# Final RMS norm: sum of squares moved from the Vector engine to the Scalar engine, with epsilon carried in a spare column of `srows`

A Trainium2 kernel in raw Bass, reviewed for correctness before it was run.

## The reference

~~~python
import numpy as np
import jax
import jax.numpy as jnp
def _softmax(x, axis=-1):
    return jax.nn.softmax(x, axis=axis)
def _gelu(x):
    return jax.nn.gelu(x, approximate=True)
def _silu(x):
    return jax.nn.silu(x)
def _sigmoid(x):
    return jax.nn.sigmoid(x)
def _layernorm(x, axis=-1, eps=1e-05):
    m = jnp.mean(x, axis=axis, keepdims=True)
    v = jnp.var(x, axis=axis, keepdims=True)
    return (x - m) / jnp.sqrt(v + eps)
def _scatter_add(tgt, idx, src, axis=0):
    return tgt.at[idx].add(src)
def _segment_sum(src, seg, n):
    return jax.ops.segment_sum(src, seg, n)
kernel_name = 'mk_flamingo_gated_d1_seqx_r4_59b707'
def setup_inputs(seed: int=0):
    np.random.seed(seed)
    _w = jnp.asarray
    def _rec_inputs():
        import jax
        import jax.numpy as jnp
        _rk = jax.random.key(seed)
        x = -0.0002928 + 1 * jax.random.normal(jax.random.fold_in(_rk, 1), (4, 512, 256), jnp.float32)
        _lenS = 512 - jax.random.randint(jax.random.fold_in(_rk, 7), (4,), 0, max(1, 512 // 4) + 1, jnp.int32)
        _lenS2 = 512 - jax.random.randint(jax.random.fold_in(_rk, 8), (4,), 0, max(1, 512 // 4) + 1, jnp.int32)
        _ctx_1024P = jax.random.normal(jax.random.fold_in(_rk, 11), (4, 16, 256), jnp.float32)
        _ctx_1024c = jax.random.dirichlet(jax.random.fold_in(_rk, 511), 0.3 * jnp.ones((16,), jnp.float32), (4, 512))
        _ctx_1024t = jnp.einsum('bsk,bkd->bsd', _ctx_1024c, _ctx_1024P)
        _ctx_1024t = _ctx_1024t * jax.lax.rsqrt(jnp.mean(jnp.square(_ctx_1024t)) + 1e-12) * 0.953939
        ctx_1024 = -1.39393e-06 + 0.999914 * (_ctx_1024t + 0.3 * jax.random.normal(jax.random.fold_in(_rk, 611), (4, 512, 256), jnp.float32))
        _g = jax.random.normal(jax.random.fold_in(_rk, 9001), (2, 1), jnp.float32)
        _g = jnp.sign(_g) * jnp.maximum(jnp.abs(_g), 1.0) + (_g == 0) * 1.0
        g_xattn = _g[0]
        g_ffn = _g[1]
        return (x, ctx_1024, g_xattn, g_ffn)
    x, ctx_1024, g_xattn, g_ffn = _rec_inputs()
    def _L0_xattn_setup():
        import jax, jax.numpy as jnp
        import numpy as np
        D_MODEL = 256
        NUM_HEADS = 16
        D_HEAD = D_MODEL // NUM_HEADS
        key = jax.random.key(seed)
        ks = jax.random.split(key, 9)
        B, L, E = (2, 512, D_MODEL)
        bound = 1.0 / np.sqrt(E)
        inp = {'query': jax.random.normal(ks[0], (B, L, E), dtype=jnp.float32), 'key': jax.random.normal(ks[1], (B, L, E), dtype=jnp.float32), 'value': jax.random.normal(ks[2], (B, L, E), dtype=jnp.float32), 'wq': jax.random.uniform(ks[3], (E, E), jnp.float32, -bound, bound), 'bq': jax.random.uniform(ks[4], (E,), jnp.float32, -bound, bound), 'wk': jax.random.uniform(ks[5], (E, E), jnp.float32, -bound, bound), 'bk': jax.random.uniform(ks[6], (E,), jnp.float32, -bound, bound), 'wv': jax.random.uniform(ks[7], (E, E), jnp.float32, -bound, bound), 'bv': jax.random.uniform(ks[8], (E,), jnp.float32, -bound, bound)}
        return inp
    _L0_xattn_all = _L0_xattn_setup()
    _L0_xattn_in = {k: v for k, v in _L0_xattn_all.items() if k in ('wq', 'bq', 'wk', 'bk', 'wv', 'bv')}
    del _L0_xattn_all
    def _L0_ffn_setup():
        import jax, jax.numpy as jnp
        import numpy as np
        D = 256
        H = 16
        DH = D // H
        DC = D // 4
        HID = 512
        G = 2
        EPG = 4
        E = G * EPG
        TOPK = 2
        EPS = 1e-06
        B, T = (2, 512)
        def _rope_sincos(t, dh):
            inv_freq = 1.0 / 10000.0 ** (jnp.arange(0, dh, 2, dtype=jnp.float32) / dh)
            ang = jnp.arange(t, dtype=jnp.float32)[:, None] * inv_freq[None, :]
            return (jnp.sin(ang), jnp.cos(ang))
        def _apply_rope(x, sin, cos):
            x1 = x[..., ::2]
            x2 = x[..., 1::2]
            r = jnp.stack([x1 * cos - x2 * sin, x1 * sin + x2 * cos], axis=-1)
            return r.reshape(x.shape)
        def _swiglu(x):
            a, b = jnp.split(x, 2, axis=-1)
            return jax.nn.silu(a) * b
        def _rmsnorm(x, w):
            return x * jax.lax.rsqrt(jnp.mean(x * x, axis=-1, keepdims=True) + EPS) * w
        key = jax.random.key(seed)
        ks = jax.random.split(key, 14)
        s = 0.02
        return {'src': jax.random.normal(ks[0], (B, T, D), jnp.float32), 'Wq': jax.random.normal(ks[1], (D, D), jnp.float32) * s, 'Wk_c': jax.random.normal(ks[2], (D, DC), jnp.float32) * s, 'Wv_c': jax.random.normal(ks[3], (D, DC), jnp.float32) * s, 'Wk': jax.random.normal(ks[4], (DC, D), jnp.float32) * s, 'Wv': jax.random.normal(ks[5], (DC, D), jnp.float32) * s, 'Wo': jax.random.normal(ks[6], (D, D), jnp.float32) * s, 'W_shared_in': jax.random.normal(ks[7], (D, 2 * HID), jnp.float32) * s, 'W_shared_out': jax.random.normal(ks[8], (HID, D), jnp.float32) * s, 'W1_shared': jax.random.normal(ks[9], (D, 2 * HID), jnp.float32) * s, 'W2_experts': jax.random.normal(ks[10], (E, HID, D), jnp.float32) * s, 'Wg_gate': jax.random.normal(ks[11], (D, G), jnp.float32) * s, 'We_gate': jax.random.normal(ks[12], (D, E), jnp.float32) * s, 'group_bias': jnp.zeros((G,), jnp.float32), 'expert_bias': jnp.zeros((E,), jnp.float32), 'norm1_w': jnp.ones((D,), jnp.float32), 'norm2_w': jnp.ones((D,), jnp.float32)}
    _L0_ffn_all = _L0_ffn_setup()
    _L0_ffn_in = {k: v for k, v in _L0_ffn_all.items() if k in ('Wq', 'Wk_c', 'Wv_c', 'Wk', 'Wv', 'Wo', 'W_shared_in', 'W_shared_out', 'W1_shared', 'W2_experts', 'Wg_gate', 'We_gate', 'group_bias', 'expert_bias', 'norm1_w', 'norm2_w')}
    del _L0_ffn_all
    return {'x': x, 'ctx_1024': ctx_1024, 'g_xattn': g_xattn, 'g_ffn': g_ffn, 'L0_xattn_wq': _L0_xattn_in['wq'], 'L0_xattn_bq': _L0_xattn_in['bq'], 'L0_xattn_wk': _L0_xattn_in['wk'], 'L0_xattn_bk': _L0_xattn_in['bk'], 'L0_xattn_wv': _L0_xattn_in['wv'], 'L0_xattn_bv': _L0_xattn_in['bv'], 'L0_ffn_Wq': _L0_ffn_in['Wq'], 'L0_ffn_Wk_c': _L0_ffn_in['Wk_c'], 'L0_ffn_Wv_c': _L0_ffn_in['Wv_c'], 'L0_ffn_Wk': _L0_ffn_in['Wk'], 'L0_ffn_Wv': _L0_ffn_in['Wv'], 'L0_ffn_Wo': _L0_ffn_in['Wo'], 'L0_ffn_W_shared_in': _L0_ffn_in['W_shared_in'], 'L0_ffn_W_shared_out': _L0_ffn_in['W_shared_out'], 'L0_ffn_W1_shared': _L0_ffn_in['W1_shared'], 'L0_ffn_W2_experts': _L0_ffn_in['W2_experts'], 'L0_ffn_Wg_gate': _L0_ffn_in['Wg_gate'], 'L0_ffn_We_gate': _L0_ffn_in['We_gate'], 'L0_ffn_group_bias': _L0_ffn_in['group_bias'], 'L0_ffn_expert_bias': _L0_ffn_in['expert_bias'], 'L0_ffn_norm1_w': _L0_ffn_in['norm1_w'], 'L0_ffn_norm2_w': _L0_ffn_in['norm2_w']}
def reference(x, ctx_1024, g_xattn, g_ffn, L0_xattn_wq, L0_xattn_bq, L0_xattn_wk, L0_xattn_bk, L0_xattn_wv, L0_xattn_bv, L0_ffn_Wq, L0_ffn_Wk_c, L0_ffn_Wv_c, L0_ffn_Wk, L0_ffn_Wv, L0_ffn_Wo, L0_ffn_W_shared_in, L0_ffn_W_shared_out, L0_ffn_W1_shared, L0_ffn_W2_experts, L0_ffn_Wg_gate, L0_ffn_We_gate, L0_ffn_group_bias, L0_ffn_expert_bias, L0_ffn_norm1_w, L0_ffn_norm2_w):
    import jax
    import jax.numpy as jnp
    def _L0_xattn_ref(query, key, value, wq, bq, wk, bk, wv, bv):
        import jax, jax.numpy as jnp
        import numpy as np
        D_MODEL = 256
        NUM_HEADS = 16
        D_HEAD = D_MODEL // NUM_HEADS
        B, L, E = query.shape
        H, Dh = (NUM_HEADS, D_HEAD)
        scale = Dh ** 0.5
        q = (query @ wq.T + bq).reshape(B, L, H, Dh).transpose(0, 2, 1, 3)
        k = (key @ wk.T + bk).reshape(B, L, H, Dh).transpose(0, 2, 1, 3)
        v = (value @ wv.T + bv).reshape(B, L, H, Dh).transpose(0, 2, 1, 3)
        scores = jnp.einsum('bhld,bhsd->bhls', q, k) / scale
        attn = jax.nn.softmax(scores, axis=-1)
        out = jnp.einsum('bhls,bhsd->bhld', attn, v)
        return out.transpose(0, 2, 1, 3).reshape(B, L, E)
    def _L0_ffn_ref(src, Wq, Wk_c, Wv_c, Wk, Wv, Wo, W_shared_in, W_shared_out, W1_shared, W2_experts, Wg_gate, We_gate, group_bias, expert_bias, norm1_w, norm2_w):
        import jax, jax.numpy as jnp
        import numpy as np
        D = 256
        H = 16
        DH = D // H
        DC = D // 4
        HID = 512
        G = 2
        EPG = 4
        E = G * EPG
        TOPK = 2
        EPS = 1e-06
        B, T = (2, 512)
        def _rope_sincos(t, dh):
            inv_freq = 1.0 / 10000.0 ** (jnp.arange(0, dh, 2, dtype=jnp.float32) / dh)
            ang = jnp.arange(t, dtype=jnp.float32)[:, None] * inv_freq[None, :]
            return (jnp.sin(ang), jnp.cos(ang))
        def _apply_rope(x, sin, cos):
            x1 = x[..., ::2]
            x2 = x[..., 1::2]
            r = jnp.stack([x1 * cos - x2 * sin, x1 * sin + x2 * cos], axis=-1)
            return r.reshape(x.shape)
        def _swiglu(x):
            a, b = jnp.split(x, 2, axis=-1)
            return jax.nn.silu(a) * b
        def _rmsnorm(x, w):
            return x * jax.lax.rsqrt(jnp.mean(x * x, axis=-1, keepdims=True) + EPS) * w
        Bb, Tt, C = src.shape
        q = (src @ Wq).reshape(Bb, Tt, H, DH).transpose(0, 2, 1, 3)
        k = (src @ Wk_c @ Wk).reshape(Bb, Tt, H, DH).transpose(0, 2, 1, 3)
        v = (src @ Wv_c @ Wv).reshape(Bb, Tt, H, DH).transpose(0, 2, 1, 3)
        sin, cos = _rope_sincos(Tt, DH)
        q = _apply_rope(q, sin, cos)
        k = _apply_rope(k, sin, cos)
        attn = jnp.einsum('bhqd,bhkd->bhqk', q, k) / np.sqrt(DH).astype(np.float32)
        attn = jax.nn.softmax(attn, axis=-1)
        sa = jnp.einsum('bhqk,bhkd->bhqd', attn, v)
        sa = sa.transpose(0, 2, 1, 3).reshape(Bb, Tt, C) @ Wo
        x = _rmsnorm(src + sa, norm1_w)
        S = Bb * Tt
        flat = x.reshape(S, C)
        shared = _swiglu(flat @ W_shared_in) @ W_shared_out
        g_probs = jax.nn.softmax(flat @ Wg_gate + group_bias, -1)
        g_idx = jnp.argmax(g_probs, axis=-1)
        e_logits = flat @ We_gate + expert_bias
        e_group = jnp.arange(E) // EPG
        in_group = e_group[None, :] == g_idx[:, None]
        e_probs = jax.nn.softmax(jnp.where(in_group, e_logits, -jnp.inf), -1)
        g_prob = jnp.take_along_axis(g_probs, g_idx[:, None], axis=1)
        p_expert = e_probs * g_prob
        topv, topi = jax.lax.top_k(p_expert, TOPK)
        w = jnp.zeros((S, E), flat.dtype).at[jnp.arange(S)[:, None], topi].set(topv)
        h = _swiglu(flat @ W1_shared)
        routed = jnp.zeros_like(shared)
        for e in range(E):
            routed = routed + h @ W2_experts[e] * w[:, e:e + 1]
        out = x + (shared + routed).reshape(Bb, Tt, C)
        return _rmsnorm(out, norm2_w)
    x = x + jnp.tanh(g_xattn[0]) * _L0_xattn_ref(_layernorm(x, axis=-1), ctx_1024, ctx_1024, L0_xattn_wq, L0_xattn_bq, L0_xattn_wk, L0_xattn_bk, L0_xattn_wv, L0_xattn_bv)
    x = x + jnp.tanh(g_ffn[0]) * _L0_ffn_ref(_layernorm(x, axis=-1), L0_ffn_Wq, L0_ffn_Wk_c, L0_ffn_Wv_c, L0_ffn_Wk, L0_ffn_Wv, L0_ffn_Wo, L0_ffn_W_shared_in, L0_ffn_W_shared_out, L0_ffn_W1_shared, L0_ffn_W2_experts, L0_ffn_Wg_gate, L0_ffn_We_gate, L0_ffn_group_bias, L0_ffn_expert_bias, L0_ffn_norm1_w, L0_ffn_norm2_w)
    return x
_drawn_inputs = setup_inputs
def setup_inputs(seed=0):
    import zlib
    import numpy as np
    out = dict(_drawn_inputs(seed))
    spreads = {'L0_ffn_group_bias': (0.0, 2.0),
     'L0_ffn_expert_bias': (0.0, 2.0),
     'L0_ffn_norm1_w': (1.0, 0.2),
     'L0_ffn_norm2_w': (1.0, 0.2)}
    factors = {'L0_xattn_bq': 8.0,
     'L0_xattn_bk': 200.0,
     'L0_ffn_Wq': 8.0,
     'L0_ffn_Wk_c': 8.0,
     'L0_ffn_Wv_c': 4.759,
     'L0_ffn_Wk': 8.0,
     'L0_ffn_Wv': 4.464,
     'L0_ffn_Wo': 4.527,
     'L0_ffn_Wg_gate': 19.846,
     'L0_ffn_We_gate': 21.341,
     'L0_ffn_W1_shared': 4.05,
     'L0_ffn_W2_experts': 4.05,
     'L0_ffn_W_shared_in': 5.25,
     'L0_ffn_W_shared_out': 5.272}
    for name, (base, spread) in spreads.items():
        noise = np.random.default_rng([zlib.crc32(name.encode()), seed]).standard_normal(out[name].shape)
        drawn = base * np.exp(spread * noise) if base else spread * noise
        out[name] = jnp.asarray(drawn.astype(out[name].dtype))
    for name, factor in factors.items():
        out[name] = (out[name] * factor).astype(out[name].dtype)
    return out
~~~

## The kernel before

This version passed the check below.

Parts that the change does not touch are left out, as marked.

~~~python
from contextlib import ExitStack
import numpy as np
import concourse.bass as bass
from concourse import mybir
F32 = mybir.dt.float32
BF16 = mybir.dt.bfloat16
I32 = mybir.dt.int32
U32 = mybir.dt.uint32
ALU = mybir.AluOpType
ACT = mybir.ActivationFunctionType
AX = mybir.AxisListType
P = 128
HG = 4
NTERM = 6
NPART = 3
MPART = 2
Q_PART = [0, 0, 0, 1, 1, 2]
K_PART = [0, 1, 2, 0, 1, 0]
LEAD = 12
FILL, FILL_STACK, FILL_ROWS = 24, 12, 10
PROB_SLOTS = 3
AT_COPY, AT_HEADS, AT_MAX, AT_ROWS = 4, 8, 9, 11
SCORE_BANKS = [0, 1, 7]
END_BANKS = [0, 1, 7, 6, 2, 3, 4, 5]
# ... lines 25 to 27 left out
def flamingo_block(nc, x, ctx_in, g_xattn, g_ffn, wq, bq, wk, bk, wv, bv,
                   f_wq, f_wkc, f_wvc, f_wk, f_wv, f_wo, f_in, f_out, f_w1, f_w2,
                   f_gg, f_ge, f_gb, f_eb, n1, n2, rope, out):
    B, L, D = x.shape
    NH = 16
    DH = D // NH
    TT = L // P
    CT = D // P
    NG = NH // HG
    HID = f_out.shape[0]
    HT = HID // P
    NE = f_w2.shape[0]
    NGRP = f_gg.shape[1]
    EPG = NE // NGRP
    NR = NGRP + NE
    NT = B * TT
    NPAIR = EPG * (EPG - 1) // 2
    NCLS = NGRP * NPAIR
    NSTAGE = 4
    META = D + 8
    ROW = META + D
    DC = f_wkc.shape[1]
    STK = NTERM * DH
    KROWS = STK + MPART
    PAIRS = NH * TT // 2
    UNITS = NH * TT
    STEPS = UNITS // NG
    KTS = NG * TT
    SCR = [16 * 5, 16 * 3]
    SC = 1.0 / float(DH) ** 0.5
    VM = DH + 1
    MROWS = MPART * HG * TT
    assert (B, L, D, DH, CT, TT, DC, EPG) == (4, 512, 256, 16, 2, 4, 64, 4)
    INST = [("c", 0), ("c", 1), ("c", 2), ("c", 3), ("s", 0), ("s", 1), ("s", 2), ("s", 3)]
    NI = len(INST)
    GROUPS = NI * NG
    N_PAIRS = NI * PAIRS
    N_RING = N_PAIRS + GROUPS
    OWNER = {"b": "A" * 4 + "V" * 6, "c": "A" * 8 + "VV", "s": "AA" + "VV" + "A" + "VV" + "AA", "fa": "AA" + "VV"}
    HOOKS = {}
# ... lines 68 to 70 left out
    CROSS_STEPS = [("stats", 0, -34), ("norm", 1, -20), ("norm", 0, -16), ("tile", 2, -12), ("empty", 2, -12), ("tile", 0, -11),
# ... lines 72 to 76 left out
    SELF_STEPS = [("stats", 0, -28), ("norm", 0, -21), ("norm", 1, -20), ("tile", 0, -14), ("empty", 0, -14), ("tile", 1, -9),
# ... lines 78 to 82 left out
    FA_STEPS = [("fatile", 0, 12), ("faempty", 0, 12), ("faempty", 1, 15), ("fatile", 1, 15), ("faempty", 2, 19), ("fatile", 2, 19),
        ("fatile", 3, 23), ("faempty", 3, 23), ("fastats", 0, 32), ("nf", 0, 43)]
    SELF_NO = {m: sum(k_ == "s" for k_, _ in INST[:m + 1]) for m in range(NI)}
# ... lines 86 to 93 left out
    BEGIN = [[2, 3, 6, 7, 0, 1, 4, 5, 8, 9], [2, 3, 6, 7, 0, 1, 4, 5, 8, 9]]
    def kind_of(stage, m):
        return "fa" if stage == "fa" else "b" if m == 0 else INST[m][0]
    ASIDE = {("proj", 0, 8): 2, ("proj", 0, 9): 3, ("proj", 1, 9): 6}
    SLOTS = []
# ... lines 99 to 109 left out
    STAGE = [key for key in SLOTS if key[0] in ("proj", "fa")]
    SLOTS = [key for key in SLOTS if key not in ASIDE]
    SLOT = {key: k for k, key in enumerate(SLOTS)}
    FILLED, EMPTIED, done = {}, {}, {"A": 0, "V": 0}
    EMPTYING = [("proj", m_, t_) for m_ in range(2) for t_ in BEGIN[m_]]
# ... lines 115 to 127 left out
    ORDER = [(0, 1), (0, 2), (0, 3), (1, 3), (1, 2), (3, 2)]
    CLASSES = [(g * EPG + a, g * EPG + b) for g in range(NGRP) for a, b in ORDER]
    RUN = [[], []]
    STARTS = [[], []]
# ... lines 132 to 136 left out
    BORDERS = [(6, 0), (6, 1), (3, 0), (1, 1), (5, 0), (2, 1), (9, 0), (4, 1), (11, 0), (7, 1), (8, 1), (10, 1)]
    assert sorted(BORDERS) == sorted((c_, lane) for lane in range(2) for c_ in STARTS[lane][1:])
    COPIES = list(dict.fromkeys(c_ for c_, _ in BORDERS))
    ETILES = []
    def take_end(name, tiles, who):
        ETILES.extend((name, t, who) for t in tiles)
    NETT = 2 * HT
    LAST = [("turn", 0), ("nets", 0, 0, 2), ("fa",), ("turn", 1), ("nets", 0, 2, 4), ("fo",), ("turn", 2),
# ... lines 145 to 148 left out
    for b_ in range(1, B):
        if b_ + 1 < B:
            LAST += [("routed", b_, 0, 6), ("sorted", b_ + 1), ("routed", b_, 6, NETT)]
        else:
            LAST += [("routed", b_, 0, NETT)]
    LAST += [("base", 0), ("borders",)] + [("base", t_) for t_ in range(1, NT)]
    for name_, *at_ in LAST:
        if name_ in ("turn", "sorted"):
# ... lines 157 to 171 left out
        else:
            take_end("base", at_, "V")
            if at_ == [NT - 1]:
                take_end("last", range(1), "V")
    EAT = {(name, t): k for k, (name, t, _) in enumerate(ETILES)}
    def end_bank(name, t):
        return ps[:, END_BANKS[EAT[name, t] % 8], :]
    def end_emptied(name, t):
        k = EAT[name, t]
        who = ETILES[k][2]
        return who, sum(w == who for _, _, w in ETILES[:k + 1])
    es = ExitStack()
    with es:
        def sb(name, shape, dt):
            return es.enter_context(nc.sbuf_tensor(name, shape, dt))
        def sem(name):
            return es.enter_context(nc.semaphore(name))
# ... lines 189 to 195 left out
        RW = 32
# ... lines 197 to 231 left out
        vp = [vv[:, i] for i in range(2)]
        srows = mix[:, 0:NT * META].rearrange("p (t c) -> p t c", t=NT)
        w2 = sb("w2", [P, HT, NE, D], F32)
        stacks = w2[:].rearrange("p k e d -> p (k e d)").bitcast(BF16).rearrange("p (x g h l) -> p x g h l", x=2, g=NG, h=HG)
# ... lines 236 to 242 left out
        NORMS = ["x", "x1", "y", "out"]
        NN = len(NORMS)
# ... lines 245 to 247 left out
        nvar = sb("nvar", [P, TT], F32)
        scale_ = sb("scale", [P, 2 * NN, TT], F32)
        shift_ = sb("shift", [P, 2 * NN, TT], F32)
        mhalf = sb("mhalf", [P, TT], F32)
# ... lines 252 to 271 left out
        oh = sb("oh", [P, NT * NCLS + NCLS], F32)
        tmp = sb("tmp", [P, 4 * NT * NCLS], F32)
        totb = sb("totb", [NT * NCLS // 2, 2, P], F32)
        placef = sb("placef", [P, NT], F32)
# ... lines 276 to 284 left out
        tok = sb("tok", [P, NT], U32)
        ssq = sb("ssq", [P, NT], F32)
        rs = sb("rs", [P, NT], F32)
        ps = es.enter_context(nc.psum_tensor("ps", [P, 8, L], F32))
        scrq = nc.dram_tensor("scrq", [2, NTERM, DH * NH, L], BF16, kind="Internal").ap()
        scrk = nc.dram_tensor("scrk", [2, NPART, DH * NH, L], BF16, kind="Internal").ap()
        scrf = nc.dram_tensor("scrf", [NT * P, ROW], F32, kind="Internal").ap()
        scrs = nc.dram_tensor("scrs", [NT * P, D], F32, kind="Internal").ap()
# ... lines 293 to 338 left out
        s_ea = sem("end_tile_emptied_by_act")
        s_ev = sem("end_tile_emptied_by_dve")
        s_th = sem("tanh_ready")
        s_zr = sem("router_shifted")
# ... lines 343 to 354 left out
        s_hb = sem("border_tile_copied")
        s_ss = sem("squares_summed")
        s_rs = sem("result_scale_ready")
        s_fin = sem("result_ready")
# ... lines 359 to 376 left out
        GATES = [(name, b_, p_) for name in ("nets", "routed") for b_ in range(B) for p_ in range(HT)]
        def gate_done(k):
            name, b, p = GATES[k]
            return end_emptied(f"{name}{b}", 2 * p + 1)[1]
        def gate_half(k):
            name, b, p = GATES[k]
            return end_emptied(f"{name}{b}", 2 * p)[1]
        BORDER_USED = {c_: EAT["borders", j_ // 2] + 1 for j_, (c_, _) in enumerate(BORDERS)}
        WRAW = [src[2][:, 0:CT, :], src[3][:, 0:CT, :], sa[0][:, 0:CT, :]]
        N_CST = 14 + 3 * (len(STARTS[0]) + len(STARTS[1]))
# ... lines 387 to 389 left out
        def _(sp):
# ... lines 391 to 428 left out
            def stack(n):
                par = n % 2
                for g in range(NG):
                    ge(sp, s_stk[g], (n - 1) * 64)
                def put(X, part, ready):
                    sp.wait_ge(ready[X], n + 1)
                    p_ = parts[X][:, part]
                    if X or Q_PART.count(part) == 1:
# ... lines 437 to 451 left out
                def queries(g):
                    sp.dma_start(qs[0:STK, g], heads(scrq, NTERM, g)).then_inc(s_stk[g], 16)
                ready = (s_p0, s_p1, s_spl)
                if n == 0:
                    for part in range(NPART):
                        put(1, part, ready[part])
                    put(0, 0, ready[0])
                    sp.wait_ge(s_scr[1], SCR[1])
                    keys(0)
                    put(0, 1, ready[1])
                    put(0, 2, ready[2])
                    sp.wait_ge(s_scr[0], SCR[0])
                    queries(0)
# ... lines 465 to 472 left out
                if n == 1:
                    for X in (1, 0):
                        for part in range(NPART):
                            put(X, part, ready[part])
                else:
                    for part in range(NPART):
                        put(0, part, ready[part])
                        put(1, part, ready[part])
                for g in range(NG):
                    ge(sp, s_sT, ((n - 1) * NG + g + 1) * STEPS)
# ... lines 483 to 511 left out
            for b in range(B):
                if b:
                    sp.wait_ge(s_srt[b - 1], 16)
                sp.dma_start(srows[:, b * TT:(b + 1) * TT, :], tiles_of(scrf, b)[:, :, 0:META]).then_inc(s_srt[b], 16)
            sp.wait_ge(s_srt[B - 1], 16)
            for b in range(B):
# ... lines 518 to 526 left out
        def _(pool):
# ... lines 528 to 535 left out
            for m in (identf, identb):
                pool.affine_select(out=m[:], in_=m[:], compare_op=ALU.not_equal, fill=1.0, base=0,
                                   pattern=[[-1, P]], channel_multiplier=1).then_inc(s_id, 1)
            link(pool.memset(mhalf[:], -0.5))
# ... lines 540 to 585 left out
            def constants():
# ... lines 587 to 591 left out
                pool.wait_ge(s_cst, 4)
                pool.affine_select(out=before_[:], in_=before_[:], compare_op=ALU.is_gt, fill=0.0, base=0,
                                   pattern=[[1, P]], channel_multiplier=-1).then_inc(s_cst, 1)
                for i in range(2):
                    pool.affine_select(out=upto[:, i, 0:cells], in_=upto[:, i, 0:cells], compare_op=ALU.is_gt, fill=0.0,
                                       base=-half * i, pattern=[[1, cells]], channel_multiplier=-1).then_inc(s_cst, 1)
                    pool.affine_select(out=upto[:, i, cells:], in_=upto[:, i, cells:], compare_op=ALU.is_gt, fill=0.0,
                                       base=-half * i, pattern=[[NT, NCLS]], channel_multiplier=-1).then_inc(s_cst, 1)
                pool.iota(tstart[:], pattern=[[P, NT]], base=0, channel_multiplier=0,
                          allow_small_or_imprecise_dtypes=True).then_inc(s_cst, 1)
                pool.iota(runno[:], pattern=[[1, 8]], base=1, channel_multiplier=0,
                          allow_small_or_imprecise_dtypes=True).then_inc(s_cst, 1)
                pool.iota(rows[:, :, D + 4], pattern=[[P, NT]], base=0, channel_multiplier=1,
                          allow_small_or_imprecise_dtypes=True).then_inc(s_cst, 1)
                pool.memset(rows[:, :, D + 5:META], 0.0).then_inc(s_cst, 1)
# ... lines 607 to 650 left out
            for b in range(B):
                for j in range(b * TT // 2, (b + 1) * TT // 2):
                    pool.wait_ge(s_ea, end_emptied(f"fout{b}", j % (TT // 2))[1])
                    for t in range(2):
                        spread(scrs, 2 * j + t, held[:, j % NSTAGE, t * D:(t + 1) * D], s_scs[j % NSTAGE])
            pool.wait_ge(s_ssh, 16 * B)
            for b in range(B):
                pool.wait_ge(s_srt[b], 16)
                pool.wait_ge(s_ef, EAT[f"sorted{b}", CT - 1] + 1)
                y = srows[:, b * TT:(b + 1) * TT, 0:D]
                pool.tensor_tensor(y, y, src[b], ALU.add).then_inc(s_y, 1)
            def result_scale(t):
                pool.wait_ge(s_ss, t + 1)
                pool.tensor_tensor(rs[:, t:t + 1], ssq[:, t:t + 1], mhalf[:, 0:1], ALU.pow).then_inc(s_rs, 1)
            outs = out.rearrange("b l c -> (b l) c")
            def store(t):
# ... lines 667 to 677 left out
        def _(act):
# ... lines 679 to 698 left out
            def normalise(m, half):
# ... lines 700 to 703 left out
                for tt in (2 * half, 2 * half + 1):
                    last = nc.scalar.activation(src[b][:, tt, :], xin[b][:, tt, :], ACT.Identity,
                                                bias=shift_[:, e, tt:tt + 1], scale=scale_[:, e, tt:tt + 1])
                last.then_inc(s_src, 1)
            def full(key):
# ... lines 709 to 779 left out
            for n in range(NI):
                for g in range(NG):
                    gi = n * NG + g
                    for s in range(STEPS):
# ... lines 784 to 788 left out
                        nc.scalar.activation(prob[:, kt % PROB_SLOTS, s % HG, :], slot_bank(("unit", u)),
                                             ACT.Exp, scale=SC).then_inc(s_exp, 1)
                        if (gi, s) == (0, AT_COPY):
                            second_part(1, 0)
# ... lines 793 to 800 left out
                                normalise(m, i)
                            elif what == "empty" and OWNER[INST[m][0]][i] == "A":
                                (cross_tile if INST[m][0] == "c" else self_tile)(m, i)
                            elif what == "part0":
                                first_part(m, i)
                            elif what == "part1":
                                second_part(m, i)
                            elif what == "faempty" and OWNER["fa"][i] == "A":
                                turned_attention(m, i)
            copy_values(GROUPS - 1)
            def end_full(name, t):
                act.wait_ge(s_ef, EAT[name, t] + 1)
                return end_bank(name, t)
            def end_turn(name, b):
                for c in range(CT):
                    nc.scalar.activation(xT[b][:, c, :], end_full(f"{name}{b}", c), ACT.Copy).then_inc(s_ea, 1)
            def tanh(k, name, b, p):
                if k >= 4:
                    act.wait_ge(s_ev, gate_half(k - 4))
                nc.scalar.activation(th[k % 4], end_full(f"{name}{b}", 2 * p), ACT.Tanh, scale=0.5).then_inc(s_th, 1)
            def held_shared(b):
                for h in range(TT // 2):
                    j = b * TT // 2 + h
                    if j >= NSTAGE:
                        act.wait_ge(s_scs[j % NSTAGE], 32 * (j // NSTAGE))
                    nc.scalar.activation(held[:, j % NSTAGE, :], end_full(f"fout{b}", h), ACT.Copy).then_inc(s_ea, 1)
            for name, *at in LAST:
                if name in ("turn", "sorted"):
                    end_turn(name, *at)
                elif name in ("nets", "routed"):
                    for p in range(HT):
                        if at[1] <= 2 * p < at[2]:
                            tanh((B * (name == "routed") + at[0]) * HT + p, name, at[0], p)
                    if (name, at[0]) == ("nets", 1) and at[2] == NETT:
                        act.wait_ge(s_zr, 1)
                        nc.scalar.activation(ez[:], zr[:], ACT.Exp).then_inc(s_ez, 1)
                elif name == "router":
                    nc.scalar.activation(oT[:], end_full("router", 0), ACT.Copy).then_inc(s_ea, 1)
                elif name == "fa":
                    for c in range(CT):
                        nc.scalar.activation(nT[:, c, :], end_full("fa", c), ACT.Copy).then_inc(s_ea, 1)
                elif name == "fout":
                    held_shared(*at)
            act.wait_ge(s_run, 1)
            act.wait_ge(s_ev, gate_done(2 * B * HT - 1))
            for j, c in enumerate(COPIES):
                if j >= 4:
                    act.wait_ge(s_ef, BORDER_USED[COPIES[j - 4]])
                at = act.value_load(btile[0:1, c:c + 1], min_val=0, max_val=NT - 1)
                nc.scalar.activation(hb[j % 4], hS[:, bass.ds(at, 1)].rearrange("p o c j -> p (o c) j"), ACT.Copy).then_inc(s_hb, 1)
        @block.vector
        def _(dve):
            k = [0]
            def mark(ins):
                k[0] += 1
                ins.then_inc(s_dve, 1)
            def settle():
                dve.wait_ge(s_dve, k[0])
            def link(ins):
                mark(ins)
                settle()
            def ready(s):
                settle()
                dve.sem_inc(s, 1)
            V = nc.vector
            V.memset(m2[:], 0.0).then_inc(s_ini, 1)
            V.memset(ps[:, 6, :], 0.0).then_inc(s_ini, 1)
            V.memset(oh[:, NT * NCLS:], 0.0).then_inc(s_ini, 1)
            V.memset(vp[0][:, :, :, DH:VM], 1.0).then_inc(s_ini, 1)
            V.memset(vp[1][:, :, :, DH:VM], 1.0).then_inc(s_ini, 1)
            for e in range(EPG):
                V.memset(rank0[:, :, :, e:e + 1], float(e)).then_inc(s_ini, 1)
            def weight(j, n):
                dve.wait_ge(s_wt, n)
                w_ = ps[:, 2 + j, :].rearrange("p (c n) -> p c n", c=CT)
                if j == 2:
                    V.tensor_copy(wT[:, j], w_).then_inc(s_wtd, 1)
                    return
                for c in range(CT):
                    V.tensor_copy(wT[:, j, c].rearrange("p (d h) -> p d h", h=NH),
                                  w_[:, c].rearrange("p (h d) -> p d h", h=NH)).then_inc(s_wtd, 1)
            def setup():
                dve.wait_ge(s_ws, 16 * N_SMALL)
                dve.wait_ge(s_tg, 1)
                V.tensor_scalar(n2_bc[:], n2_bc[:], tg[:, 1:2], None, ALU.mult).then_inc(s_ini, 1)
                for w_, raw in [(fq[:, c_, :], hT[:, 0, c_ * D:(c_ + 1) * D]) for c_ in range(CT)] + [(fkv[0:DC, :], hT[0:DC, 1, 0:D])]:
                    for f in range(2):
                        V.tensor_copy(w_[:, f * P:(f + 1) * P].rearrange("p (j h) -> p j h", h=NH),
                                      raw.rearrange("p (h j f) -> p f j h", f=2, j=DH // 2)[:, f]).then_inc(s_ini, 1)
                dve.wait_ge(s_ini, 5 + EPG + 1 + 6)
                dve.sem_inc(s_set, 1)
            def statistics(b, kind, t):
                ge(dve, s_ny[kind], b)
                for tt in range(TT):
                    mark(V.bn_stats(bst[:, NORMS.index(kind), tt, :], t[:, tt, :]))
                ready(s_bst[kind])
            def scaled(b, kind, dst, t, w):
                e = 2 * NORMS.index(kind) + b % 2
                dve.wait_ge(s_ny[kind], b + 1)
                for tt in range(TT):
                    mark(V.scalar_tensor_tensor(out=dst[:, tt, :], in0=t[:, tt, :], scalar=scale_[:, e, tt:tt + 1], in1=w[:],
                                                op0=ALU.mult, op1=ALU.mult))
                settle()
            def stats(m):
                kind, b = INST[m]
# ... lines 906 to 922 left out
            def cross_values(m, h):
# ... lines 924 to 933 left out
                if h:
                    dve.wait_ge(s_tv, EMPTIED["proj", m, 9][1])
                    ready(s_vp)
            def rotate(m, X, half):
                t = 2 + 3 * X + half
# ... lines 939 to 943 left out
                else:
# ... lines 945 to 948 left out
                    dve.wait_ge(s_tv, EMPTIED["proj", m, t][1])
                    ready(s_rot[X])
            def sum_of(m, X):
                dve.wait_ge(s_rot[X], SELF_NO[m])
# ... lines 953 to 993 left out
            def row_max(q):
# ... lines 995 to 1000 left out
                if p + 1 == PAIRS // NG:
# ... lines 1002 to 1007 left out
                    mark(V.tensor_tensor(o[:, 1], m, o[:, 0], ALU.subtract))
                    ready(s_m2)
            def heads_out(gi):
                kind, b = group_inst(gi)
# ... lines 1012 to 1070 left out
            def end_settle(name, t):
                dve.wait_ge(s_ev, end_emptied(name, t)[1])
            ee = ez[:, :, NGRP:NR].rearrange("p t (g e) -> p t g e", g=NGRP)
            el = lg[:, :, NGRP:NR].rearrange("p t (g e) -> p t g e", g=NGRP)
            ohc = oh[:, 0:NT * NCLS].rearrange("p (c t) -> p c t", c=NCLS)
            def route_logits():
                logits = end_full("logits", 0).rearrange("p (t b n) -> p b t n", t=TT, b=B)[:, :, :, 0:NR]
                V.tensor_tensor(lg[:].rearrange("p (b t) n -> p b t n", b=B), logits,
                                gb_bc[:].unsqueeze(1).unsqueeze(1).to_broadcast([P, B, TT, NR]), ALU.add).then_inc(s_ev, 1)
            def route_shift():
                end_settle("logits", 0)
# ... lines 1082 to 1084 left out
                mark(V.tensor_tensor(zr[:, :, NGRP:NR].rearrange("p t (g e) -> p t g e", g=NGRP), el,
                                     emx[:].unsqueeze(3).to_broadcast([P, NT, NGRP, EPG]), ALU.subtract))
                ready(s_zr)
            def route_group():
                dve.wait_ge(s_ez, 1)
# ... lines 1090 to 1109 left out
            def classes():
                for j, (x0, x1) in enumerate(ORDER):
                    mark(V.tensor_tensor(ohc[:, j::NPAIR, :].rearrange("p g t -> p t g"), cmp[:, :, :, x0], cmp[:, :, :, x1], ALU.mult))
                ready(s_oh)
            def lanes():
                one, three, a, b = (wab[:, i] for i in range(4))
# ... lines 1116 to 1125 left out
            def run_numbers():
                dve.wait_ge(s_cst, N_CST)
                n = 2 * NCLS * NT
                t = tmp[:, 0:n].rearrange("p (x c t) -> p x c t", x=2, c=NCLS)
                link(V.tensor_tensor(t, ohc.unsqueeze(1).to_broadcast([P, 2, NCLS, NT]),
                                     tabs[:, 4:6, :].unsqueeze(3).to_broadcast([P, 2, NCLS, NT]), ALU.mult))
                link(V.tensor_reduce(rows[:, :, D + 2:D + 4].rearrange("p t x -> p x t"), t.rearrange("p x c t -> p x t c"), AX.X, ALU.add))
            def totals():
                o = end_full("totals", 0)[0:NT * NCLS // 2, 0:2 * P]
                V.tensor_copy(totb[:], o.rearrange("p (i j) -> p i j", i=2)).then_inc(s_ev, 1)
                end_settle("totals", 0)
                dve.sem_inc(s_tot, 1)
            def places():
                o = end_full("places", 0)
                t = tmp[:, 0:NCLS * NT].rearrange("p (c t) -> p c t", c=NCLS)
                link(V.tensor_tensor(t, ohc, o[:, 0:NCLS * NT].rearrange("p (c t) -> p c t", c=NCLS), ALU.mult))
                link(V.tensor_reduce(placef[:], t.rearrange("p c t -> p t c"), AX.X, ALU.add))
                mark(V.tensor_copy(place[:], placef[:]))
                V.tensor_copy(bs[:], o[:, NCLS * NT:NCLS * NT + NCLS]).then_inc(s_ev, 1)
                ready(s_plc)
            def runs():
                end_settle("places", 0)
                link(V.tensor_tensor(leq[:], tstart[:].unsqueeze(2).to_broadcast([P, NT, NCLS]),
                                     bs[:].unsqueeze(1).to_broadcast([P, NT, NCLS]), ALU.is_ge))
                link(V.tensor_scalar(bs[:], bs[:], float(NT * P - 1), None, ALU.min))
                t = tmp[:].rearrange("p (x t c) -> p x t c", x=4, t=NT)
                mark(V.tensor_tensor(t, leq[:].unsqueeze(1).to_broadcast([P, 4, NT, NCLS]),
                                     tabs[:, 0:4, :].unsqueeze(2).to_broadcast([P, 4, NT, NCLS]), ALU.mult))
# ... lines 1154 to 1156 left out
                mark(V.tensor_copy(ebase[:], rbe[:, 2:4, :]))
                ready(s_run)
            def sorted_weights():
                for b in range(B):
                    dve.wait_ge(s_srt[b], 16)
                wv, rn = srows[:, :, D:D + 2], srows[:, :, D + 2:D + 4]
                mark(V.tensor_copy(tok[:], srows[:, :, D + 4]))
                link(V.tensor_tensor(wb[:], rn, rbe[:, 0:2, :].rearrange("p x t -> p t x"), ALU.is_equal))
                link(V.tensor_tensor(wb[:], wb[:], wv, ALU.mult))
                link(V.tensor_tensor(wrest[:], wv, wb[:], ALU.subtract))
                for lane in range(2):
                    t = tmp[:, 0:8 * NT].rearrange("p (r t) -> p r t", r=8)
                    link(V.tensor_tensor(t, rn[:, :, lane].unsqueeze(1).to_broadcast([P, 8, NT]),
                                         runno[:].unsqueeze(2).to_broadcast([P, 8, NT]), ALU.is_equal))
                    link(V.tensor_tensor(t, t, wrest[:, :, lane].unsqueeze(1).to_broadcast([P, 8, NT]), ALU.mult))
                    link(V.tensor_reduce(wsel[:, lane, :], t, AX.X, ALU.add))
            def gate(k):
                name, b, p = GATES[k]
                dve.wait_ge(s_th, k + 1)
                if k:
                    dve.wait_ge(s_ev, gate_done(k - 1))
                V.scalar_tensor_tensor(out=uu[:, k % 2, :], in0=th[k % 4], scalar=1.0, in1=end_full(f"{name}{b}", 2 * p),
                                       op0=ALU.add, op1=ALU.mult).then_inc(s_ev, 1)
                end_settle(f"{name}{b}", 2 * p)
                V.scalar_tensor_tensor(out=hS[:, b * TT:(b + 1) * TT, p, :], in0=uu[:, k % 2, :].rearrange("p (t j) -> p t j", t=TT),
                                       scalar=0.5, in1=end_full(f"{name}{b}", 2 * p + 1).rearrange("p (t j) -> p t j", t=TT),
                                       op0=ALU.mult, op1=ALU.mult).then_inc(s_ev, 1)
            def border(j):
                r = end_full("borders", j)
                for i in range(2):
                    c, lane = BORDERS[2 * j + i]
                    at = dve.value_load(btile[0:1, c:c + 1], min_val=0, max_val=NT - 1)
                    y = srows[:, bass.ds(at, 1), 0:D].rearrange("p o c -> p (o c)")
                    x = RUN[lane][c] - 1
                    ins = V.scalar_tensor_tensor(out=y, in0=r[:, i * D:(i + 1) * D], scalar=wsel[:, lane, x:x + 1], in1=y,
                                                 op0=ALU.mult, op1=ALU.add)
                    if i:
                        ins.then_inc(s_ev, 1)
                        end_settle("borders", j)
                    else:
                        link(ins)
            def base(t):
                r = end_full("base", t)
                y = srows[:, t, 0:D]
                first = V.scalar_tensor_tensor(out=y, in0=r[:, 0:D], scalar=wb[:, t, 0:1], in1=y, op0=ALU.mult, op1=ALU.add)
                if t < NT - 1:
                    link(first)
                else:
                    first.then_inc(s_ev, 1)
                    end_settle("base", t)
                    r = end_full("last", 0)
                V.scalar_tensor_tensor(out=y, in0=r[:, D:2 * D], scalar=wb[:, t, 1:2], in1=y, op0=ALU.mult, op1=ALU.add).then_inc(s_ev, 1)
                end_settle(*(("base", t) if t < NT - 1 else ("last", 0)))
            def squares(t):
                y = srows[:, t, 0:D]
                mark(V.tensor_tensor_reduce(out=tmp[:, 0:D], in0=y, in1=y, scale=1.0 / D, scalar=1e-6, op0=ALU.mult, op1=ALU.add,
                                            accum_out=ssq[:, t:t + 1]))
                ready(s_ss)
                if t >= 8:
                    dve.wait_ge(s_st[t % 8], 16 * (t // 8))
                elif t == 0:
                    for i in range(NSTAGE):
                        dve.wait_ge(s_scs[i], 16 * NT // NSTAGE)
                    dve.wait_ge(s_sx1, 16 * B)
                mark(V.tensor_tensor(ostage[:, t % 8, :], y, n2_bc[:], ALU.mult))
            def finish(t):
                o = ostage[:, t % 8, :]
                dve.wait_ge(s_rs, t + 1)
                settle()
                mark(V.scalar_tensor_tensor(out=o, in0=o, scalar=rs[:, t:t + 1], in1=xin[t // TT][:, t % TT, :],
                                            op0=ALU.mult, op1=ALU.add))
                ready(s_fin)
            gate(0)
            gate(1)
            for h in range(TT // 2):
                add_tile(src[B - 1], h, end_full("fo", h)).then_inc(s_ev, 1)
            end_settle("fo", 1)
            statistics(B - 1, "y", src[B - 1])
            gate(2)
            norm_y(B - 1)
            gate(3)
            gate(4)
            gate(5)
            route_logits()
            route_shift()
            gate(6)
            route_group()
            route_rank(1)
            route_rank(2)
            route_rank(3)
            route_weights()
            classes()
            gate(7)
            lanes()
            gate(8)
            run_numbers()
            gate(9)
            totals()
            gate(10)
            gate(11)
            places()
            for k_ in range(12, 16):
                gate(k_)
            runs()
            for k_ in range(16, 2 * B * HT):
                gate(k_)
                if k_ == 24:
                    sorted_weights()
            settle()
            dve.wait_ge(s_run, 1)
            dve.wait_ge(s_y, B)
            base(0)
            for j in range(len(BORDERS) // 2):
                border(j)
            squares(0)
            for t in range(1, NT):
                if t < NT - 1:
                    base(t)
                    finish(t - 1)
                else:
                    finish(t - 1)
                    base(t)
                squares(t)
            finish(NT - 1)
        @block.tensor
        def _(pe):
            MM, TR = nc.tensor.matmul, nc.tensor.transpose
            def turn_weight(j):
                pe.wait_ge(s_wn[j], 16)
                for c in range(CT):
                    for o in range(CT):
                        last = TR(ps[:, 2 + j, c * D + o * P:c * D + (o + 1) * P], WRAW[j][:, o, c * P:(c + 1) * P], identf[:])
                last.then_inc(s_wt, 1)
            slots = [0]
            waited = {"A": 0, "V": 0}
            def emptied(key):
                if key[0] == "unit":
                    pe.wait_ge(s_exp, key[1] + 1)
                elif key[0] == "turned":
                    pe.wait_ge(s_mts, key[1] + 1)
                else:
                    who, count = EMPTIED[key]
                    if count > waited[who]:
                        waited[who] = count
                        pe.wait_ge(s_ta if who == "A" else s_tv, count)
            def take(key):
                if key in ASIDE:
                    return slot_bank(key)
                k = slots[0]
                slots[0] += 1
                assert SLOTS[k] == key
                if k >= 3:
                    emptied(SLOTS[k - 3])
                return slot_bank(key)
            def turn(o, t, c):
                for tt in range(TT):
                    last = TR(o[:, tt * P:(tt + 1) * P], t[:, tt, c * P:(c + 1) * P], identf[:])
                return last
            def product(o, terms):
                for j, (w, r) in enumerate(terms):
                    last = MM(o, w, r, start=(j == 0), stop=(j == len(terms) - 1))
                return last
            def row_tile(o, h, w, r, rows):
                for t in range(2):
                    tt = 2 * h + t
                    last = product(o[:, t * D:(t + 1) * D], [(w[:, c, tt * P:(tt + 1) * P], r[:, c, :]) for c in range(rows)])
                return last
            def cross_tile(m, t):
                b = INST[m][1]
                o = take(("proj", m, t))
                if t < CT:
                    if t == 0:
                        pe.wait_ge(s_src, 2 * (m + 1))
# ... lines 1330 to 1508 left out
            def end_empty(k):
                name, t, who = ETILES[k]
                pe.wait_ge(s_ea if who == "A" else s_ev, end_emptied(name, t)[1])
            def end_take(name, t):
                k = ends[0]
# ... lines 1514 to 1528 left out
            def sorted_turn(b):
                pe.wait_ge(s_srt[b], 16)
                for c in range(CT):
                    turn(end_take(f"sorted{b}", c), srows[:, b * TT:(b + 1) * TT, :], c).then_inc(s_ef, 1)
            def router():
                o = end_take("router", 0)
# ... lines 1535 to 1555 left out
            HALF = NT * NCLS // 2
# ... lines 1557 to 1585 left out
            def borders():
                for j in range(len(BORDERS) // 2):
# ... lines 1588 to 1593 left out
                    last.then_inc(s_ef, 1)
            def base(t):
                if t == 0:
                    pe.wait_ge(s_w2, 16 * NE)
                    pe.wait_ge(s_run, 1)
                if t % TT == 0:
                    end_empty(EAT[f"routed{t // TT}", NETT - 1])
                o = end_take("base", t)
                for lane in range(2):
                    if t == NT - 1 and lane:
# ... lines 1604 to 1610 left out
            for name, *at in LAST:
# ... lines 1612 to 1637 left out
                else:
                    base(*at)
            assert ends[0] == len(ETILES)
N_BIAS, N_SMALL, N_LARGE, N_LATE = 4, 5, 10, 3
# ... lines 1642 to 1646 left out
_INS = ["x", "ctx_1024", "g_xattn", "g_ffn", "L0_xattn_wq", "L0_xattn_bq", "L0_xattn_wk", "L0_xattn_bk", "L0_xattn_wv",
# ... lines 1648 to 1650 left out
def kernel(**inputs):
# ... lines 1652 to 1656 left out
    B, L, D = given["x"].shape
    given["rope"] = rope_table(L, 16, 16)
    for name, a in given.items():
        arrays[f"in_{name}_dram"] = a
        args.append(nc.dram_tensor(f"in_{name}_dram", a.shape, mybir.dt.from_np(a.dtype), kind="ExternalInput").ap())
    args.append(nc.dram_tensor("out_dram", (B, L, D), F32, kind="ExternalOutput").ap())
# ... lines 1663 to 1666 left out
~~~

## The change

The tail of the kernel is bound by the Vector engine, which does `base`, `border`, the squares and the final scaling for every tile. The change hands the squares to the Scalar engine, idle by then, as one `ACT.Square` with `accum_out=ssq[:, t:t + 1]` per tile. Epsilon comes in through column `D` of `srows`, set to `(1e-6 * D) ** 0.5`, so that with `scale=1.0 / D ** 0.5` the accumulated sum is the mean square plus 1e-6. The Vector engine keeps the multiplication by `n2_bc` (now `weighted`) and `finish`.

~~~diff
--- before.py
+++ after.py
@@ -847,8 +847,12 @@
                 if j >= 4:
                     act.wait_ge(s_ef, BORDER_USED[COPIES[j - 4]])
                 at = act.value_load(btile[0:1, c:c + 1], min_val=0, max_val=NT - 1)
                 nc.scalar.activation(hb[j % 4], hS[:, bass.ds(at, 1)].rearrange("p o c j -> p (o c) j"), ACT.Copy).then_inc(s_hb, 1)
+            for t in range(NT):
+                act.wait_ge(s_ev, end_emptied(*(("base", t) if t < NT - 1 else ("last", 0)))[1])
+                nc.scalar.activation(tmp[:, 0:D + 1], srows[:, t, 0:D + 1], ACT.Square, scale=1.0 / D ** 0.5,
+                                     accum_out=ssq[:, t:t + 1]).then_inc(s_ss, 1)
         @block.vector
         def _(dve):
             k = [0]
             def mark(ins):
@@ -1206,13 +1210,10 @@
                     end_settle("base", t)
                     r = end_full("last", 0)
                 V.scalar_tensor_tensor(out=y, in0=r[:, D:2 * D], scalar=wb[:, t, 1:2], in1=y, op0=ALU.mult, op1=ALU.add).then_inc(s_ev, 1)
                 end_settle(*(("base", t) if t < NT - 1 else ("last", 0)))
-            def squares(t):
+            def weighted(t):
                 y = srows[:, t, 0:D]
-                mark(V.tensor_tensor_reduce(out=tmp[:, 0:D], in0=y, in1=y, scale=1.0 / D, scalar=1e-6, op0=ALU.mult, op1=ALU.add,
-                                            accum_out=ssq[:, t:t + 1]))
-                ready(s_ss)
                 if t >= 8:
                     dve.wait_ge(s_st[t % 8], 16 * (t // 8))
                 elif t == 0:
                     for i in range(NSTAGE):
@@ -1261,23 +1262,23 @@
             for k_ in range(16, 2 * B * HT):
                 gate(k_)
                 if k_ == 24:
                     sorted_weights()
-            settle()
+            link(V.memset(srows[:, :, D:D + 1], (1e-6 * D) ** 0.5))
             dve.wait_ge(s_run, 1)
             dve.wait_ge(s_y, B)
             base(0)
             for j in range(len(BORDERS) // 2):
                 border(j)
-            squares(0)
+            weighted(0)
             for t in range(1, NT):
                 if t < NT - 1:
                     base(t)
                     finish(t - 1)
                 else:
                     finish(t - 1)
                     base(t)
-                squares(t)
+                weighted(t)
             finish(NT - 1)
         @block.tensor
         def _(pe):
             MM, TR = nc.tensor.matmul, nc.tensor.transpose
~~~

## The check

The check is the build for the chip, then a run in the instruction-level simulator with its race detector on. The run must end, and the outputs must be finite and agree with the reference within bounds. The ways it can end:

A. it passes
B. a data race: two accesses to the same memory (SBUF, PSUM or DRAM) that nothing orders, a PSUM bank conflict among them
C. a semaphore race: a wait that different increments can meet, or an increment or clear that is not ordered with a wait and can change what the wait sees
D. deadlock or hang: instructions wait on each other for ever, whether the build finds the cycle, the simulator stops, or the run times out
E. NaN or inf turns up in an output or on the way
F. wrong values: finite, but they differ from the reference by more than the check allows
G. a read of memory that was never written or still holds another tile's data, or an access out of bounds
H. the build refuses the kernel: no space, an operand or instruction that the hardware rules do not allow, or a check of the builder such as low-precision accumulation
I. the chip stops the program with an error

## The review, before the run

**`srows` tile 0: the least trusted place.** The Scalar engine reads `srows[:, t, 0:D + 1]` after `act.wait_ge(s_ev, end_emptied(...("base", t)...)[1])`. That is sufficient only if nothing writes tile t after `base(t)`.

For t = 0 this does not hold. `LAST` ends with `[("base", 0), ("borders",)] + [("base", t_) ...]`, so the `s_ev` count of `("base", 0)` comes before all six border tiles. The Vector engine runs `base(0)`, then `border(0..5)`, then `weighted(0)`. Each border does a read-modify-write of `srows[:, bass.ds(at, 1), 0:D]`, with `at` loaded from `btile` in the range 0 to NT-1.

The old `squares(0)` stood after the borders on the Vector engine. The new square(0) is released before them.

Could the earlier Scalar waits order it? The copies of `hS` wait on `s_ef` for `BORDER_USED[COPIES[j - 4]]`. `COPIES` has 11 entries, so the last wait names `COPIES[6]`, class 4, in border tile 3. `s_ef` says that the Tensor engine filled the bank, not that the Vector engine applied it. The Tensor engine may run ahead: bank reuse is 8 tiles back, and base 0 plus six borders fit in eight banks. So no chain leads from any border write to square(0).

A run that starts inside the first 128 sorted rows puts a border in tile 0. Class 1 does so when class 0 has fewer than 128 of the 2048 tokens; the mean over 12 classes is about 171. A detector that treats the dynamic slice as the whole range objects whatever the data. By time, the borders of classes 1 and 2 are in border tiles 1 and 2, well before the 11 copies end, so the numbers may still come out right.

For t ≥ 1, `base(t)` follows all borders and nothing writes the tile later. That is safe.

**`tmp`.** All 16 squares write `tmp[:, 0:D + 1]`. Square(t+1) waits for `base(t+1)`, which follows `finish(t-1)`, which needs `s_rs` ≥ t and so square(t-1). Square(t) itself is not covered, and the Scalar engine never waits on `s_ss`. Two consecutive writes of one buffer thus rest on engine order alone, except for the last pair, where `finish(NT - 2)` precedes `base(NT - 1)`. The rest of the kernel settles even write-after-read on one engine, as with `link` around `bs` in `runs`. This is a second exposure to the race detector. Earlier Vector uses of `tmp` are linked before `base(0)`, and 768 columns hold 257.

**Column D.** `wv` reads it in `sorted_weights` at gate 24, with links, and `wb`, `wrest` and `wsel` are copies. The linked memset comes later and reaches the Scalar engine through `s_ev`. Pool writes and Tensor reads use only columns 0 to D-1; `tok` comes from D+4. Safe.

**`ssq`, `s_ss`, `s_rs`.** There are sixteen ordered increments from the Scalar engine. Pool waits for t+1, and columns are distinct. Safe.

**Deadlock.** `finish(t-1)` needs square(t-1), which needs only `base(t-1)`. At the end, `finish(NT - 2)` needs base 14, already done, and the last square waits on `("last", 0)`. No cycle.

**Numerics.** (1/16)² times the sum of y², plus (0.016/16)² = 1e-6, matches the old formula. The Trainium skill's "ScalarE: Activation LUTs" gives scale before the function and an accumulator output. The extra column is finite and written.

**Build and memory rules.** SBUF operands, F32, immediate scale: nothing unusual.

**Values.** They are wrong only if square(0) overtakes a border in tile 0; only 128 rows would be affected.

Chances: A 0.20, B 0.70, C 0.01, D 0.01, E 0.01, F 0.04, G 0.01, H 0.02, I 0.00.

Forecast: B.

## The result

The version failed with a data race.

~~~text
RaceCondition: Single-core race (core 0)
WRITE(tmp) without proper synchronization with prior op WRITE(tmp) which is Activation instruction #805, but this WRITE is only synchronized with Activation instructions through #804.
Prior Instruction I-3181 : ACT Activation wait:S[end_tile_emptied_by_dve]>=70 out=[dt.float32@tmp_set:[[768, 128], [1, 257]], dt.float32@ssq_set:[[16, 128], [1, 1]]] in=[dt.float32@mix_set:[[5248, 128], [1, 257]], 0, 0.0625, 0] func=ActivationFunctionType.Square  update:S[squares_summed]++1
Current Instruction I-3183 : ACT Activation wait:S[end_tile_emptied_by_dve]>=77 out=[dt.float32@tmp_set:[[768, 128], [1, 257]], dt.float32@ssq_set+1:[[16, 128], [1, 1]]] in=[dt.float32@mix_set+264:[[5248, 128], [1, 257]], 0, 0.0625, 0] func=ActivationFunctionType.Square  update:S[squares_summed]++1
~~~

## The repair

A later version passed the same check. Against the failing version:

~~~diff
--- before.py
+++ after.py
@@ -844,19 +844,21 @@
             act.wait_ge(s_run, 1)
             act.wait_ge(s_ev, gate_done(2 * B * HT - 1))
             for j, c in enumerate(COPIES):
                 if j >= 4:
                     act.wait_ge(s_ef, BORDER_USED[COPIES[j - 4]])
                 at = act.value_load(btile[0:1, c:c + 1], min_val=0, max_val=NT - 1)
                 nc.scalar.activation(hb[j % 4], hS[:, bass.ds(at, 1)].rearrange("p o c j -> p (o c) j"), ACT.Copy).then_inc(s_hb, 1)
             for t in range(NT):
                 act.wait_ge(s_ev, end_emptied(*(("base", t) if t < NT - 1 else ("last", 0)))[1])
-                nc.scalar.activation(tmp[:, 0:D + 1], srows[:, t, 0:D + 1], ACT.Square, scale=1.0 / D ** 0.5,
+                if t >= 2:
+                    act.wait_ge(s_ss, t - 1)
+                nc.scalar.activation(tmp[:, t % 2 * (D + 1):(t % 2 + 1) * (D + 1)], srows[:, t, 0:D + 1], ACT.Square, scale=1.0 / D ** 0.5,
                                      accum_out=ssq[:, t:t + 1]).then_inc(s_ss, 1)
         @block.vector
         def _(dve):
             k = [0]
             def mark(ins):
                 k[0] += 1
                 ins.then_inc(s_dve, 1)
             def settle():
                 dve.wait_ge(s_dve, k[0])
~~~

## Why

**The fault.** Every trip of the new loop on the Scalar engine writes the same scrap region:

`nc.scalar.activation(tmp[:, 0:D + 1], srows[:, t, 0:D + 1], ACT.Square, ...)`

The only wait before it is `act.wait_ge(s_ev, end_emptied(...)[1])`. That wait says that the Vector engine has finished `base(t)`. Except in the last trip, where `finish(NT - 2)` precedes `base(NT - 1)`, it does not prove the previous square finished.

**The two instructions in the message.** A row of `srows` has META = 256 + 8 = 264 columns.
- I-3181 reads `mix_set` at offset 0 and accumulates into `ssq_set`, so it is t = 0.
- I-3183 reads `mix_set+264` and accumulates into `ssq_set+1`, so it is t = 1.
- The waits are 70 and 77. Between them lie six `border` increments and one from `base(1)`, seven in all.

**Why 77 does not cover square(0).** In trip t = 1 the Vector engine runs `base(1)` first and `finish(0)` after it. Only `finish(0)` waits on `s_rs`, which Pool raises after `s_ss`. So `s_ev` can reach 77 with square(0) still unfinished, and the Scalar engine has no wait on `s_ss` of its own.

The message says the same. Square(0) is Activation instruction #805, and the current write is ordered only "through #804". That bound fits a chain from the last `hb` copy through the Tensor engine and the borders, but the Tensor engine's lines for it are left out.

**What used to order it.** The deleted `squares(t)` wrote `tmp[:, 0:D]` under `mark(...)`, followed by `ready(s_ss)`. `ready` calls `settle()`, which waits for every marked Vector instruction. Moving the work to the Scalar engine kept the scrap buffer and dropped that wait.

**The repair.** Two changes act together.
- The output becomes `tmp[:, t % 2 * (D + 1):(t % 2 + 1) * (D + 1)]`, that is columns 0–256 or 257–513 of 768. Neighbouring trips no longer touch the same bytes, so square(1) needs no wait for square(0).
- `if t >= 2: act.wait_ge(s_ss, t - 1)` covers the reuse of a half. Only these squares raise `s_ss`, once each. As the squares finish in issue order, a value of t - 1 means that squares 0 to t - 2 are complete, and square(t - 2) was the last writer of that half.

This is real ordering, so the repair removes the race and does not merely hide it.

The new wait may be redundant. For t ≥ 2, `base(t)` follows `finish(t - 2)`, which already needs square(t - 2). Rotation without the wait was not run. Neither was one buffer with `act.wait_ge(s_ss, t)` for t ≥ 1, which would also order the writes but make each square wait for the one before.

**What had nothing to do with it.** The epsilon column, `scale=1.0 / D ** 0.5`, the `link(V.memset(...))` and `weighted` are unchanged in the passing version.

The wait of square(0) on `("base", 0)`, ahead of the borders, is unchanged too, and the check passed with it. The evidence does not settle why. An ordering may stand in lines left out, or the detector may resolve `bass.ds(at, 1)` to the loaded value while the drawn data put no border in tile 0. Whether tile 0 is safe for every routing is open.

## On a chip

Harm from the reported race is unlikely (tile 0 is a separate, open matter): no printed line reads the squares left in `tmp` after this point, and the sums go to separate columns of `ssq`, which Pool reads only after `s_ss`. The Trainium skill's "PSUM — Partial Sum Buffer" also calls the ScalarE queue strict FIFO. This rests on the code and that page; no chip run is shown.

## The review in hindsight

The letter was right, and the review did name the reported race: "Square(t) itself is not covered, and the Scalar engine never waits on `s_ss`." The step that got there followed `base(t+1)` back through `finish(t-1)` to square(t-1), one trip short. It also correctly excepted the last pair.

The ranking was wrong. It put tile 0 and the borders first and called `tmp` "a second exposure". The repaired version keeps the same wait for square(0) and passed, so tile 0 was not what failed the check. "So no chain leads from any border write to square(0)" was stated flatly, although part of the Tensor engine's `borders` is not printed. Whether a border falls in tile 0 also depends on where the runs start, which the review itself noted.

The `tmp` conflict needed no data and no hidden lines. The diff shows the deciding evidence: the removed lines wrote `tmp` under `mark(...)` and `ready(s_ss)`, which settles, and the added lines write the whole of `tmp[:, 0:D + 1]` each trip with no such wait. Setting the deleted wait beside the new loop could have put `tmp` first.

## What to carry to other kernels

When work moves to another engine, list the waits that the old engine's helpers supplied, and check that each buffer the work touches still has one, scrap outputs that nobody reads included. Here the race detector did not accept the Scalar engine's program order as ordering between two writes of the same bytes. For each reused buffer, follow the wait back to the exact earlier trip it proves finished; a chain one trip short does not cover a single buffer, and a rotation of two needs a chain that reaches the trip before last.
